# A change to a kernel

A Trainium2 kernel in raw Bass. Each change is traced through the code before it is run; then its result is given, and at the end why.

## The inputs

The reference program's inputs, by name, type and shape:

~~~text
L0_attn_x: float32 [1, 2048, 128]
L0_attn_in_proj_w: float32 [772, 128]
L0_attn_conv_w: float32 [512, 4]
L0_attn_conv_b: float32 [512]
L0_attn_dt_bias: float32 [4]
L0_attn_A_log: float32 [4]
L0_attn_D: float32 [4]
L0_attn_norm_w: float32 [256]
L0_attn_out_proj_w: float32 [128, 256]
L0_attn_ln_w: float32 [128]
L0_attn_ln_b: float32 [128]
L0_ffn_wqkv: float32 [2, 128, 1536]
L0_ffn_q_scale: float32 [2, 64]
L0_ffn_k_scale: float32 [2, 64]
L0_ffn_wo: float32 [2, 512, 128]
L0_ffn_ln_g: float32 [2, 128]
L0_ffn_ln_b: float32 [2, 128]
L0_ffn_w1: float32 [2, 128, 682]
L0_ffn_b1: float32 [2, 682]
L0_ffn_w2: float32 [2, 341, 128]
L0_ffn_b2: float32 [2, 128]
L1_attn_w_down_q: float32 [64, 128]
L1_attn_w_down_kv: float32 [64, 128]
L1_attn_w_up_q: float32 [1024, 64]
L1_attn_w_up_k: float32 [1024, 64]
L1_attn_w_up_v: float32 [1024, 64]
L1_attn_w_out: float32 [128, 1024]
L1_attn_ln_scale: float32 [128]
L1_attn_ln_bias: float32 [128]
L1_ffn_input_ids: int32 [2, 64]
L1_ffn_gate_w: float32 [16, 128]
L1_ffn_gate_b: float32 [16]
L1_ffn_w13: float32 [16, 128, 128]
L1_ffn_w2: float32 [16, 128, 64]
L1_ffn_w13_s: float32 [128, 128]
L1_ffn_w2_s: float32 [128, 64]
~~~

## The kernel

This version passes the check below. Parts that the changes do not touch are left out, as marked.

~~~python
import concourse.bass as bass
from concourse import mybir
from concourse.alu_op_type import AluOpType as ALU
from contextlib import ExitStack
import numpy as np
F32 = mybir.dt.float32
F32R = mybir.dt.float32r
BF16 = mybir.dt.bfloat16
ACT = mybir.ActivationFunctionType
AX = mybir.AxisListType
P = 128
D = 128
S = 2048
T = S // P
CH = 512
NC = S // CH
EPS = 1e-5
class Chain:
    def __init__(self, eng, sem):
        self.eng, self.sem, self.n = eng, sem, 0
    def __call__(self, ins):
        self.n += 1
        ins.then_inc(self.sem, 1)
        self.eng.wait_ge(self.sem, self.n)
class Space:
# ... lines 26 to 33 left out
    def sb(self, name, shape, dt=F32):
        return self.stack.enter_context(self.nc.sbuf_tensor(f"{self.name}.{name}", shape, dt))
    def ps(self, name, shape, dt=F32):
        return self.stack.enter_context(self.nc.psum_tensor(f"{self.name}_{name}", shape, dt))
    def sem(self, name):
        holder = self.nc.semaphore(f"{self.name}_{name}")
        sem = holder.__enter__()
        Space.used.append((holder, sem))
        return sem
def clear_semaphores(nc):
    with nc.Block() as block:
        @block.gpsimd
        def _(pool):
            for _, sem in Space.used:
                pool.sem_clear(sem)
    while Space.used:
        Space.used.pop()[0].__exit__(None, None, None)
def normalise(nc, name, src, dst, scale=None, shift=None, residual=None):
    with Space(nc, name) as sp:
        stats = sp.sb("stats", [P, T, 6])
        moments = sp.sb("moments", [P, T, 2])
        spread = sp.sb("spread", [P, T])
        eps = sp.sb("eps", [P, 1])
        order, var_ready, std_ready = sp.sem("order"), sp.sem("var"), sp.sem("std")
        scaled, eps_ready, shifted = sp.sem("scaled"), sp.sem("eps_ready"), sp.sem("shifted")
        with nc.Block() as block:
            @block.vector
            def _(dve):
                nc.vector.memset(eps[:], EPS).then_inc(eps_ready, 1)
                for t in range(T):
                    nc.vector.bn_stats(stats[:, t], src[:, t]).then_inc(order, 1)
                for t in range(T):
                    dve.wait_ge(order, t + 1)
# ... lines 67 to 69 left out
                link = Chain(dve, order)
# ... lines 71 to 77 left out
                else:
                    for t in range(T):
                        nc.vector.scalar_tensor_tensor(out=dst[:, t], in0=src[:, t], scalar=moments[:, t, 0:1],
                                                       in1=scale, op0=ALU.subtract, op1=ALU.mult).then_inc(scaled, 1)
# ... lines 82 to 86 left out
            if scale is not None:
                @block.gpsimd
                def _(pool):
                    nc.gpsimd.tensor_tensor(residual[:], residual[:], shift.unsqueeze(1).broadcast_to([P, T, D]),
                                            ALU.add).then_inc(shifted, 1)
            @block.scalar
            def _(act):
                act.wait_ge(eps_ready, 1)
                act.wait_ge(var_ready, 1)
                nc.scalar.activation(spread[:], moments[:, :, 1], ACT.Sqrt,
                                     bias=eps[:, 0:1]).then_inc(std_ready, 1)
HEADS_S, HEAD_S, STATE = 4, 64, 128
INNER = HEADS_S * HEAD_S
TAPS = 4
def state_space(nc, dram, const, x_tok, out_tok):
    ident, upto, after, ones = const["ident"], const["upto"], const["after"], const["ones"]
    HP = HEADS_S * P
    with Space(nc, "ss") as sp:
        w_xbc = sp.sb("w_xbc", [P, 4 * P])
        w_zdt = sp.sb("w_zdt", [P, INNER + HEADS_S])
        conv_w = sp.sb("conv_w", [P, 4, TAPS])
        conv_b = sp.sb("conv_b", [P, 4])
        rows = sp.sb("rows", [P, 3 * HEADS_S + 2 * D])
        norm_w = sp.sb("norm_w", [P, 2])
        w_out = sp.sb("w_out", [P, 2, D])
        xbc = sp.sb("xbc", [P, 4, S])
        gate = sp.sb("gate", [P, T, INNER])
        dt = sp.sb("dt", [P, T, HEADS_S])
        decay = sp.sb("decay", [P, T, HEADS_S])
# ... lines 116 to 122 stand in the diff
            proj = sa.ps("proj", [P, 4, CH])
            zdt = sa.ps("zdt", [P, 2, CH])
            turn_done, xT_ready, pads = sa.sem("turn_done"), sa.sem("xT_ready"), sa.sem("pads")
            proj_done, raw_ready, conv_done = sa.sem("proj_done"), sa.sem("raw_ready"), sa.sem("conv_done")
            zdt_done, z_read, order = sa.sem("zdt_done"), sa.sem("z_read"), sa.sem("order")
            with nc.Block() as block:
                @block.sync
                def _(sync):
                    for dst, src in ((w_xbc, "w_xbc"), (w_zdt, "w_zdt"), (conv_w, "conv_w"), (conv_b, "conv_b"),
                                     (rows, "ss_rows"), (norm_w, "norm_w"), (w_out, "w_out_s")):
                        sync.dma_start(dst[:], dram[src]).then_inc(w_loaded, 16)
                @block.gpsimd
                def _(pool):
                    nc.gpsimd.memset(raw[:, :, 0:TAPS - 1], 0.0).then_inc(pads, 1)
                @block.tensor
                def _(pe):
                    pe.wait_ge(const["x_loaded"], 16)
                    pe.wait_ge(const["loaded"], const["count"])
                    for g in range(NC):
                        if g >= 2:
                            pe.wait_ge(xT_ready, g - 1)
                        for k in range(4):
                            ins = nc.tensor.transpose(turned[:, g % 2, k * P:(k + 1) * P], x_tok[:, 4 * g + k],
# ... lines 146 to 158 stand in the diff
                            if n >= 4:
# ... lines 160 to 165 stand in the diff
                        act.wait_ge(turn_done, g + 1)
                        nc.scalar.activation(xT[:, g * CH:(g + 1) * CH], turned[:, g % 2], ACT.Copy)\
                            .then_inc(xT_ready, 1)
# ... lines 169 to 180 stand in the diff
                            n = ct * NC + c
# ... lines 182 to 262 stand in the diff
            return ap.unsqueeze(2).broadcast_to([P, HEADS_S, width])
        with Space(nc, "ssc") as sc:
            xb = sc.sb("xb", [P, 2, 3 * P])
            steps = sc.sb("steps", [P, 2, HP])
            fade = sc.sb("fade", [P, 2, HP])
            gram = sc.sb("gram", [P, 2, P])
            mix = sc.sb("mix", [P, 2, HP])
            x_dt = sc.sb("x_dt", [P, 2, INNER])
            x_st = sc.sb("x_st", [P, 2, INNER])
            x_sk = sc.sb("x_sk", [P, 2, INNER])
            state = sc.sb("state", [P, 2, INNER])
            y = sc.sb("y", [P, INNER])
            turned = sc.ps("turned", [P, 2, CH])
            between = sc.ps("between", [P, 2, CH])
            y_ps = sc.ps("y_ps", [P, 2, CH])
# ... lines 278 to 284 stand in the diff
                @block.tensor
                def _(pe):
                    def front(c):
                        cols = slice(c * P, (c + 1) * P)
                        if c >= 2:
                            pe.wait_ge(m["xb_ready"], c - 1)
                            pe.wait_ge(m["fade_ready"], c - 1)
                        for k in range(3):
                            nc.tensor.transpose(turned[:, c % 2, k * P:(k + 1) * P], xbc[:, k, cols], ident[:])
# ... lines 294 to 297 left out
                        nc.tensor.matmul(between[:, c % 2], after[:], steps[:, c % 2], start=True, stop=True)\
                            .then_inc(m["front"], 1)
                    front(0)
                    for c in range(T):
# ... lines 302 to 305 left out
                        if c >= 2:
                            pe.wait_ge(m["y_read"], c - 1)
                        for h in range(HEADS_S):
                            nc.tensor.matmul(y_ps[:, c % 2, h * HEAD_S:(h + 1) * HEAD_S],
                                             mix[:, c % 2, h * P:(h + 1) * P],
                                             x_dt[:, c % 2, h * HEAD_S:(h + 1) * HEAD_S], start=True, stop=True)
                        pe.wait_ge(m["state_ready"], c + 1)
                        nc.tensor.matmul(y_ps[:, c % 2, INNER:], xbc[:, 3, c * P:(c + 1) * P], state[:, c % 2],
                                         start=True, stop=True).then_inc(m["y_done"], 1)
                        nc.tensor.matmul(st_ps[:, 0:INNER], xb[:, c % 2, INNER:], x_st[:, c % 2],
                                         start=True, stop=True).then_inc(m["st_done"], 1)
                @block.gpsimd
                def _(pool):
                    def steps_of(c):
                        if c >= 2:
                            pool.wait_ge(m["front"], c - 1)
                        nc.gpsimd.tensor_tensor(steps[:, c % 2].rearrange(h4, h=HEADS_S),
                                                upto[:].unsqueeze(1).broadcast_to([P, HEADS_S, P]),
                                                per_head(decay[:, c], P), ALU.mult).then_inc(m["steps_ready"], 1)
                    nc.gpsimd.memset(state[:, 0], 0.0).then_inc(m["state_ready"], 1)
                    steps_of(0)
                    for c in range(T):
                        if c + 1 < T:
                            steps_of(c + 1)
                        pool.wait_ge(m["xb_ready"], c + 1)
                        if c >= 2:
                            pool.wait_ge(m["st_done"], c - 1)
                            pool.wait_ge(m["gated"], c - 1)
                        x = xb[:, c % 2, 0:INNER].rearrange(h4, h=HEADS_S)
                        for dst, by in ((x_dt, dt[:, c]), (x_sk, skip), (x_st, dt_after[:, c])):
                            ins = nc.gpsimd.tensor_tensor(dst[:, c % 2].rearrange(h4, h=HEADS_S), x, per_head(by),
                                                          ALU.mult)
# ... lines 338 to 343 stand in the diff
                            act.wait_ge(m["st_done"], c - 1)
                            act.wait_ge(m["x_ready"], c - 1)
                        nc.scalar.activation(xb[:, c % 2], turned[:, c % 2, 0:3 * P], ACT.Copy)\
                            .then_inc(m["xb_ready"], 1)
# ... lines 348 to 353 stand in the diff
                    def mixes(c):
                        dve.wait_ge(m["front"], c + 1)
                        nc.vector.tensor_tensor(gram[:, c % 2], gs_ps[:, 0:P], upto[:], ALU.mult)\
                            .then_inc(m["gram_ready"], 1)
                        dve.wait_ge(m["gram_ready"], c + 1)
                        dve.wait_ge(m["fade_ready"], c + 1)
                        if c >= 2:
                            dve.wait_ge(m["y_done"], c - 1)
                        nc.vector.tensor_tensor(mix[:, c % 2].rearrange(h4, h=HEADS_S),
                                                fade[:, c % 2].rearrange(h4, h=HEADS_S),
                                                gram[:, c % 2].unsqueeze(1).broadcast_to([P, HEADS_S, P]), ALU.mult)\
                            .then_inc(m["mix_ready"], 1)
                    mixes(0)
# ... lines 367 to 381 stand in the diff
                                                     y_ps[:, c % 2, INNER:].rearrange(h4, h=HEADS_S),
                                                     per_head(grow_upto[:, c]), ALU.mult))
                        nc.vector.tensor_tensor(y[:], y[:], y_ps[:, c % 2, 0:INNER], ALU.add).then_inc(m["y_read"], 1)
                        dve.wait_ge(m["y_read"], c + 1)
# ... lines 386 to 400 stand in the diff
                    def turn(t):
                        if t >= 2:
                            pe.wait_ge(m["yT_ready"], t - 1)
                        for k in range(2):
                            ins = nc.tensor.transpose(turned[:, t % 2, k * P:(k + 1) * P], gate[:, t, k * P:(k + 1) * P],
                                                      ident[:])
                        ins.then_inc(m["turn_done"], 1)
                    turn(0)
                    for t in range(T):
# ... lines 410 to 433 stand in the diff
                        nc.scalar.activation(yT[:, t % 2], turned[:, t % 2, 0:INNER], ACT.Copy)\
                            .then_inc(m["yT_ready"], 1)
# ... lines 436 to 447 stand in the diff
    normalise(nc, "n0", out_tok, out_tok)
    clear_semaphores(nc)
DEPTH = 2
HEADS_L, HEAD_L, WINDOW = 8, 64, 64
INNER_L = HEADS_L * HEAD_L
PAIRS = HEADS_L // 2
KEYS = WINDOW + P
HIDDEN = 341
# ... lines 456 to 461 left out
def attention_layer(nc, dram, const, tables, layer, src, dst):
    with Space(nc, f"la{layer}") as sp:
# ... lines 464 to 470 left out
def project_qkv(nc, dram, const, tables, layer, src, wo, qkT, v, inverse):
    ident, plain_turns, wqkv, rows = const["ident"], tables["turns"], tables["wqkv"], tables["rows"]
    LAG = 3
    SLOTS = LAG + 1
    QK = 2 * INNER_L
    with Space(nc, f"lp{layer}") as s:
# ... lines 477 to 479 left out
        square = s.sb("square", [P, 2, QK])
        rotated = s.sb("rotated", [P, SLOTS, QK])
        crossed = s.sb("crossed", [P, 2, QK])
        turned = s.ps("turned", [P, 2, CH])
        qk_ps = s.ps("qk_ps", [P, 2, 2, CH])
        v_ps = s.ps("v_ps", [P, 2, CH])
        m = {n: s.sem(n) for n in ("turn_done", "low_ready", "high_ready", "zeroed", "qk_done", "v_done", "v_read",
# ... lines 487 to 497 left out
        with nc.Block() as block:
            @block.sync
            def _(sync):
                sync.dma_start(wo[:], dram[f"wo{layer}"]).then_inc(m["wo_loaded"], 16)
                sync.wait_ge(m["wo_loaded"], 16)
            @block.tensor
            def _(pe):
# ... lines 505 to 511 left out
                def project(t):
                    h = hT[:, t * P:(t + 1) * P]
                    pe.wait_ge(m["low_ready"], t // 4 + 1)
                    pe.wait_ge(m["high_ready"], t // 4 + 1)
                    if t >= 2:
                        pe.wait_ge(m["square_ready"], t - 1)
                        pe.wait_ge(m["sin_done"], t - 1)
                    for k in range(2):
                        ins = nc.tensor.matmul(qk_ps[:, t % 2, k], h, wqkv[:, cols(k)], start=True, stop=True)
                    ins.then_inc(m["qk_done"], 1)
                    if t >= 2:
                        pe.wait_ge(m["v_read"], t - 1)
                    nc.tensor.matmul(v_ps[:, t % 2], h, wqkv[:, cols(2)], start=True, stop=True)\
                        .then_inc(m["v_done"], 1)
# ... lines 526 to 549 left out
            def _(act):
                def take_low(g):
                    act.wait_ge(m["turn_done"], g + 1)
                    nc.scalar.activation(hT[0:64, cols(g)], turned[0:64, g % 2], ACT.Copy).then_inc(m["low_ready"], 1)
# ... lines 554 to 559 left out
                def root(t):
                    act.wait_ge(m["clipped"], t + 1)
                    nc.scalar.activation(inverse[:, t], inverse[:, t], ACT.Sqrt).then_inc(m["root_ready"], 1)
                def take_v(t):
                    act.wait_ge(m["v_done"], t + 1)
                    nc.scalar.activation(v[:, t], v_ps[:, t % 2], ACT.Copy).then_inc(m["v_read"], 1)
# ... lines 566 to 585 left out
            def _(dve):
# ... lines 587 to 592 left out
                def cosines(t):
# ... lines 594 to 597 left out
                    nc.vector.tensor_tensor(by_head(rotated[:, t % SLOTS]), heads_of(t), angles(t, 0, 0, HEAD_L),
                                            ALU.mult).then_inc(m["cos_done"], 1)
# ... lines 600 to 608 left out
                def norms(t):
                    dve.wait_ge(m["square_ready"], t + 1)
                    nc.vector.tensor_reduce(inverse[:, t], square[:, t % 2].rearrange("p (h d) -> p h d", d=HEAD_L), AX.X,
                                            ALU.add).then_inc(m["summed"], 1)
# ... lines 613 to 632 left out
            def _(pool):
# ... lines 634 to 636 left out
                for g in range(NC):
                    tiles = slice(4 * g, 4 * g + 4)
                    nc.gpsimd.tensor_tensor(turns[:, tiles], plain_turns[:, tiles], by_angle, ALU.mult)\
                        .then_inc(m["turns_ready"], 1)
                def add(t):
# ... lines 642 to 644 left out
                    nc.gpsimd.tensor_tensor(both, both, crossed[:, t % 2], ALU.add).then_inc(m["added"], 1)
                def scale_keys(t):
# ... lines 647 to 649 left out
                    nc.gpsimd.tensor_tensor(keys, keys, inverse[:, t, HEADS_L:].unsqueeze(2)
                                            .broadcast_to([P, HEADS_L, HEAD_L]), ALU.mult).then_inc(m["scaled"], 1)
# ... lines 652 to 656 left out
def attend_local(nc, const, layer, band, qkT, v, inverse, wo, src, dst):
    ident = const["ident"]
    HH = HEADS_L // 2
    U = 2 * T
    W = 2 * P
    SLOTS = 3
    with Space(nc, f"lt{layer}") as s:
        probs = s.sb("probs", [P, SLOTS, HH, W])
        before = s.sb("before", [P, 2, HH * P])
        own = s.sb("own", [P, 2, HH * P])
        most = s.sb("most", [P, 2, HH])
        bias = s.sb("bias", [P, 2, HH])
        total = s.sb("total", [P, SLOTS, HH])
# ... lines 670 to 673 left out
        prod = s.ps("prod", [P, CH])
        names = ["zeroed", "sim_done", "max_ready", "bias_ready", "exp_done", "recip_ready", "probs_ready",
                 "turn_done", "own_ready", "before_ready", "o_done", "oT_ready", "prod_done", "added"]
        m = {n: s.sem(n) for n in names}
        def first_key(u):
            return WINDOW if u < 2 else 0
        with nc.Block() as block:
# ... lines 681 to 747 left out
            def _(pool):
                nc.gpsimd.memset(probs[:, :, :, 0:P], 0.0).then_inc(m["zeroed"], 1)
                for u in range(U):
                    slot = u % SLOTS
                    pool.wait_ge(m["recip_ready"], u + 1)
                    p = probs[:, slot, :, WINDOW:]
                    nc.gpsimd.tensor_tensor(p, p, total[:, slot].unsqueeze(2).broadcast_to([P, HH, KEYS]),
                                            ALU.mult).then_inc(m["probs_ready"], 1)
            @block.scalar
            def _(act):
                act.wait_ge(m["zeroed"], 1)
                def exps(u):
# ... lines 760 to 764 left out
                    for b in range(2):
                        for k in range(2):
                            slot = 2 * b + k
                            head = half * HH + 2 * k + b
                            ins = nc.scalar.activation(probs[:, u % SLOTS, slot, WINDOW + lo:],
                                                       sim[:, u % 2, b, k * KEYS + lo:(k + 1) * KEYS], ACT.Exp,
                                                       scale=inverse[:, t, head:head + 1],
                                                       bias=bias[:, u % 2, slot:slot + 1],
                                                       accum_out=total[:, u % SLOTS, slot:slot + 1])
# ... lines 774 to 785 left out
            def _(dve):
                def biases(u):
# ... lines 788 to 794 left out
                    nc.vector.scalar_tensor_tensor(out=bias[:, u % 2].rearrange("p (b k) -> p b k", b=2),
# ... lines 796 to 798 left out
                                                   op0=ALU.mult, op1=ALU.mult).then_inc(m["bias_ready"], 1)
                def invert(u):
                    dve.wait_ge(m["exp_done"], u + 1)
                    nc.vector.reciprocal(total[:, u % SLOTS], total[:, u % SLOTS]).then_inc(m["recip_ready"], 1)
# ... lines 803 to 811 left out
                for u in range(U + 3):
# ... lines 813 to 818 left out
                    if u >= 4 and u % 2 == 0:
                        t = (u - 4) // 2
                        dve.wait_ge(m["prod_done"], t + 1)
                        nc.vector.tensor_tensor(dst[:, t], prod[:, 0:D], src[:, t], ALU.add).then_inc(m["added"], 1)
def feed_forward(nc, dram, const, tables, layer, x):
# ... lines 824 to 826 left out
    with Space(nc, f"ff{layer}") as sp:
# ... lines 828 to 836 left out
        stats = sp.sb("stats", [P, T, 6])
        moments = sp.sb("moments", [P, T, 2])
        spread = sp.sb("spread", [P, T])
        eps = sp.sb("eps", [P, 1])
        warm = sp.sb("warm", [P, 1])
        loaded = sp.sem("loaded")
        with Space(nc, f"fp{layer}") as s:
            turned = s.ps("turned", [P, 2, CH])
            a_ps = s.ps("a_ps", [P, 2, CH])
            g_ps = s.ps("g_ps", [P, 2, CH])
            prod = s.ps("prod", [P, 2, CH])
            m = {n: s.sem(n) for n in ("turn_done", "hT_ready", "a_done", "g_done", "gelu_ready", "hidden_ready",
# ... lines 849 to 854 left out
            with nc.Block() as block:
                @block.sync
                def _(sync):
                    for d, n in ((norm, "ffn_norm"), (w1, "w1"), (b1, "b1"), (w2, "w2"), (b2, "b2")):
                        sync.dma_start(d[:], dram[f"{n}{layer}"]).then_inc(loaded, 16)
                    if layer + 1 < DEPTH:
                        load_projection(sync, dram, tables, layer + 1)
                @block.gpsimd
                def _(pool):
                    for g in range(NC):
                        tiles = slice(4 * g, 4 * g + 4)
                        nc.gpsimd.tensor_copy(h[:, tiles, 0:HALF], x[:, tiles, 0:HALF]).then_inc(m["half_ready"], 1)
                    pool.wait_ge(loaded, 5 * 16)
                    pool.wait_ge(m["shift_done"], NC)
                    pool.wait_ge(m["half_ready"], NC)
                    pool.wait_ge(m["h_ready"], NC)
                    for g in range(NC):
                        tiles = slice(4 * g, 4 * g + 4)
                        nc.gpsimd.tensor_tensor(x[:, tiles], x[:, tiles], b2[:].unsqueeze(1).broadcast_to([P, 4, D]),
                                                ALU.add).then_inc(m["biased"], 1)
# ... lines 875 to 923 left out
                def _(act):
# ... lines 925 to 932 left out
                    for g in range(NC):
                        tiles = slice(4 * g, 4 * g + 4)
# ... lines 935 to 946 left out
                def _(dve):
# ... lines 948 to 958 left out
                    def centre(g):
                        tiles = slice(4 * g, 4 * g + 4)
# ... lines 961 to 979 left out
                    def add(t):
# ... lines 981 to 1016 left out
                def _(sync):
                    load_projection(sync, dram, tables, 0)
                    sync.dma_start(band32[:], dram["band"]).then_inc(got, 16)
                    sync.dma_start(tables["turns"][:], dram["turns"]).then_inc(tables["loaded"], 16)
                @block.gpsimd
                def _(pool):
                    nc.gpsimd.memset(tables["moved"][:, 0:1], 0.0)
                    nc.gpsimd.memset(tables["moved"][:, P + 1:], 0.0)
                    nc.gpsimd.tensor_copy(tables["moved"][:, 1:P + 1], const["ident"][:])
                @block.vector
                def _(dve):
                    dve.wait_ge(got, 16)
                    nc.vector.tensor_copy(tables["band"][:], band32[:])
# ... lines 1030 to 1034 left out
            def _(dve):
                nc.vector.tensor_tensor(x[:], x[:], cur[:], ALU.add)
    normalise(nc, "n1", x, x)
HEADS_G, HEAD_G, LATENT = 16, 64, 64
# ... lines 1039 to 1041 left out
RT = 4
QH = QW // 2
# ... lines 1044 to 1047 left out
def latent_attention(nc, dram, const, x, acc):
# ... lines 1049 to 1052 left out
    with Space(nc, "g") as sp:
# ... lines 1054 to 1058 left out
        with Space(nc, "ga") as s:
# ... lines 1060 to 1064 left out
            turned = s.ps("turned", [P, 2, CH])
# ... lines 1066 to 1072 left out
                def _(sync):
                    for d, n in ((norm, "g_norm"), (w_down, "w_down"), (w_v, "w_v"), (w_o, "w_o")):
                        sync.dma_start(d[:], dram[n]).then_inc(m["loaded"], 16)
                    sync.dma_start(waves[:], dram["g_waves"]).then_inc(waves_loaded, 16)
# ... lines 1077 to 1130 left out
                def _(pool):
                    nc.gpsimd.memset(mixers[:, 0:2], 0.0)
# ... lines 1133 to 1142 left out
        bias = sp.sb("bias", [P, 2])
        sums = sp.sb("sums", [P, 2, RT, 2])
# ... lines 1145 to 1150 left out
        turned = sp.ps("turned", [P, CH])
# ... lines 1152 to 1215 left out
            def _(pool):
                nc.gpsimd.memset(near[:], 0.0).then_inc(m["zeroed"], 1)
                for n in range(PIECES):
                    pool.wait_ge(m["first_free"], 2 * n + 2)
                    nc.gpsimd.tensor_tensor(cos_part[:, n % 2], cos_part[:, n % 2], sin_part[:, n % 2], ALU.add)\
                        .then_inc(m["roped"], 1)
                nc.gpsimd.memset(zero[:], 0.0)
                nc.gpsimd.memset(mixed[:], 0.0)
                nc.gpsimd.memset(sums[:], 1.0)
                nc.gpsimd.memset(recip[:], 1.0)
            @block.tensor
            def _(pe):
                pe.wait_ge(w_loaded[0], 16)
                for n in range(PIECES):
                    kind, c_ = n % 2, n // 2
                    for swap in range(2):
                        use = 2 * n + swap
                        if use >= 4:
                            pe.wait_ge(m["first_free"], use - 3)
                        projected(score[:, use % 4], 0, kind, swap, slice(c_ * CH, (c_ + 1) * CH))\
                            .then_inc(m["first_full"], 1)
# ... lines 1237 to 1263 left out
            def _(act):
                for n in range(PIECES):
                    kind, c_ = n % 2, n // 2
                    act.wait_ge(m["roped"], n + 1)
                    if kind == 0 and c_:
                        act.wait_ge(m["k_loaded"], 64 * c_)
                    nc.scalar.activation(first_part(n, 0), cos_part[:, n % 2], ACT.Copy)\
                        .then_inc(m["high_ready"], 1)
# ... lines 1272 to 1301 left out
        def exps(act, slot, w, r, count):
            act.wait_ge(m["bias_ready"], count)
            for k in range(2):
                nc.scalar.activation(probs[:, slot, k * 2 * CH:(k + 1) * 2 * CH],
                                     score[:, 2 * k:2 * k + 2].rearrange("p b n -> p (b n)"), ACT.Exp,
                                     bias=bias[:, slot:slot + 1],
                                     accum_out=sums[:, w, r, k:k + 1]).then_inc(m["exp_done"], 1)
# ... lines 1309 to 1362 left out
        def make_parts(pool, g, j, at, half, kind):
            n = 3 * (2 * half + kind)
            both = raw[:, kind]
            total = both[:, 0:QH]
# ... lines 1367 to 1370 left out
            nc.gpsimd.tensor_tensor(total, total, both[:, QH:], ALU.add).then_inc(m["order"], 1)
# ... lines 1372 to 1378 left out
            nc.gpsimd.tensor_tensor(high, total, zero[:].broadcast_to([P, QH]), ALU.add).then_inc(m["order"], 1)
# ... lines 1380 to 1565 left out
def experts(nc, dram, const, x):
    ident = const["ident"]
    E = EXPERTS
    with Space(nc, "e") as sp:
        xT = sp.sb("xT", [P, S])
# ... lines 1571 to 1577 left out
        with Space(nc, "ea") as s:
# ... lines 1579 to 1588 left out
            total = s.sb("total", [P, T])
            comb = s.sb("comb", [P, T, 64])
            turned = s.ps("turned", [P, 2, CH])
# ... lines 1592 to 1595 left out
            with nc.Block() as block:
                @block.sync
                def _(sync):
                    for d, n in ((router, "router"), (rows, "router_bias"), (lower, "lower"), (copy32, "head_copy")):
                        sync.dma_start(d[:], dram[n]).then_inc(m["loaded"], 16)
                    for d, n in ((w_gate, "w_gate"), (w_up, "w_up_e"), (w_down, "w_down_e")):
                        sync.dma_start(d[:], dram[n]).then_inc(w_loaded, 16)
# ... lines 1603 to 1622 left out
                def _(act):
                    for g in range(NC):
                        act.wait_ge(m["turn_done"], g + 1)
                        nc.scalar.activation(xT[:, g * CH:(g + 1) * CH], turned[:, g % 2], ACT.Copy)\
                            .then_inc(m["xT_ready"], 1)
                    act.wait_ge(m["score_done"], 1)
                    nc.scalar.activation(score[:].rearrange("p t e -> p (t e)"), score_ps[:, 0:T * E], ACT.Sigmoid)\
                        .then_inc(m["score_ready"], 1)
                @block.gpsimd
                def _(pool):
                    nc.gpsimd.memset(comb[:], 0.0).then_inc(m["zeroed"], 1)
                @block.vector
                def _(dve):
                    link = Chain(dve, m["order"])
# ... lines 1637 to 1667 left out
        with Space(nc, "eb") as s:
            hidden = s.sb("hidden", [P, GROUPS, S])
            gated = s.sb("gated", [P, 2, CH])
# ... lines 1671 to 1673 left out
            prod = s.ps("prod", [P, 2, CH])
            m = {n: s.sem(n) for n in ("g_done", "u_done", "silu_ready", "mult_done", "hidden_ready", "prod_done",
                                       "added")}
            with nc.Block() as block:
# ... lines 1678 to 1706 left out
                def _(act):
                    for n in range(NC * GROUPS):
                        act.wait_ge(m["g_done"], n + 1)
                        if n >= 2:
                            act.wait_ge(m["mult_done"], n - 1)
                        nc.scalar.activation(gated[:, n % 2], g_ps[:, n % 2], ACT.Silu).then_inc(m["silu_ready"], 1)
                @block.vector
                def _(dve):
# ... lines 1715 to 1730 left out
                    def add(t):
# ... lines 1732 to 1741 left out
def build(nc, dram, out, stages=4):
    with Space(nc, "top") as top:
# ... lines 1744 to 1746 left out
        const["x_loaded"], const["loaded"] = nc.alloc_semaphore("x_loaded"), nc.alloc_semaphore("consts_loaded")
        const["count"] = 3 * 16
        stored = nc.alloc_semaphore("stored")
        Space.used = []
        with nc.Block() as block:
            @block.sync
            def _(sync):
                sync.dma_start(x_tok[:], dram["x"].rearrange("(t p) d -> p t d", p=P)).then_inc(const["x_loaded"], 16)
                for n in ("ident", "upto", "after"):
                    sync.dma_start(const[n][:], dram[n]).then_inc(const["loaded"], 16)
            @block.vector
            def _(dve):
                nc.vector.memset(const["ones"][:], 1.0)
                dve.wait_ge(const["loaded"], const["count"])
                nc.vector.tensor_copy(const["ident16"][:], const["ident"][:])
# ... lines 1762 to 1773 left out
                def _(sync):
                    sync.dma_start(out.rearrange("(t p) d -> p t d", p=P), last[:]).then_inc(stored, 16)
                    sync.wait_ge(stored, 16)
def _layout(i):
# ... lines 1778 to 1799 left out
    scale = base[None].astype(np.float64) ** power[:, None]
# ... lines 1801 to 1830 left out
    order = np.r_[0:HEAD_G:2, 1:HEAD_G:2]
    turned = np.r_[1:HEAD_G:2, 0:HEAD_G:2]
# ... lines 1833 to 1868 left out
~~~

## The check

Each version is built for the chip and then run in the instruction-level simulator with its race detector on. The run must end, and the outputs must be finite and agree with the reference within bounds. A version can fail by a data race, a semaphore race, a deadlock, NaN or inf, wrong values, a read of memory that it has not written, or a refusal by the build. The simulator fills memory that was never written with NaN and refuses most reads of bytes that still belong to an earlier tile.

## Change 1, to the kernel above

~~~diff
--- before.py
+++ after.py
@@ -116,7 +116,19 @@
         w_loaded = sp.sem("w_loaded")
         dt_bias, a_log, skip = rows[:, 0:4], rows[:, 4:8], rows[:, 8:12]
         ln_w, ln_b = rows[:, 12:12 + D], rows[:, 12 + D:12 + 2 * D]
+        DECAY_MIN = -200.0
+        HT = T * HEADS_S
+        grow = sp.sb("grow", [P, 3, HT])
+        dt_after = sp.sb("dt_after", [P, T, HEADS_S])
         with Space(nc, "ssa") as sa:
+            size = sa.sb("size", [P, T, HEADS_S])
+            top = sa.sb("top", [P, T, HEADS_S])
+            a_exp = sa.sb("a_exp", [P, HEADS_S])
+            e = sa.sb("e", [P, T, HEADS_S])
+            u = sa.sb("u", [P, T, HEADS_S])
+            lu = sa.sb("lu", [P, T, HEADS_S])
+            d_v, d_a, dt_read, sums_done, grown = (sa.sem("d_v"), sa.sem("d_a"), sa.sem("dt_read"),
+                                                   sa.sem("sums_done"), sa.sem("grown"))
             xT = sa.sb("xT", [P, S])
             raw = sa.sb("raw", [P, 2, TAPS - 1 + S])
             turned = sa.ps("turned", [P, 2, CH])
@@ -146,13 +158,7 @@
                                                       ident[:])
                         ins.then_inc(turn_done, 1)
                     pe.wait_ge(w_loaded, 7 * 16)
-                    for ct in range(4):
-                        if ct == 2:
-                            for t in range(T):
-                                if t >= 2:
-                                    pe.wait_ge(z_read, t - 1)
-                                nc.tensor.matmul(zdt[:, t % 2, 0:INNER + HEADS_S], xT[:, t * P:(t + 1) * P], w_zdt[:],
-                                                 start=True, stop=True).then_inc(zdt_done, 1)
+                    def project(ct):
                         for c in range(NC):
                             n = ct * NC + c
                             pe.wait_ge(xT_ready, c + 1)
@@ -160,6 +166,23 @@
                                 pe.wait_ge(raw_ready, n - 3)
                             nc.tensor.matmul(proj[:, n % 4], w_xbc[:, ct * P:(ct + 1) * P],
                                              xT[:, c * CH:(c + 1) * CH], start=True, stop=True).then_inc(proj_done, 1)
+                    def gates(tiles):
+                        for t in tiles:
+                            if t >= 2:
+                                pe.wait_ge(z_read, t - 1)
+                            nc.tensor.matmul(zdt[:, t % 2, 0:INNER + HEADS_S], xT[:, t * P:(t + 1) * P], w_zdt[:],
+                                             start=True, stop=True).then_inc(zdt_done, 1)
+                    project(0)
+                    project(1)
+                    gates(range(0, 8))
+                    project(2)
+                    gates(range(8, T))
+                    project(3)
+                    pe.wait_ge(d_v, 3)
+                    flat = decay[:].rearrange("p t h -> p (t h)")
+                    for k, mask in enumerate((upto, after, ones)):
+                        ins = nc.tensor.matmul(turned[:, 0, k * HT:(k + 1) * HT], mask[:], flat, start=True, stop=True)
+                    ins.then_inc(sums_done, 1)
                 @block.scalar
                 def _(act):
                     for g in range(NC):
@@ -169,12 +192,7 @@
                     def silu(ct):
                         act.wait_ge(conv_done, ct + 1)
                         nc.scalar.activation(xbc[:, ct], xbc[:, ct], ACT.Silu, bias=conv_b[:, ct:ct + 1])
-                    for ct in range(4):
-                        if ct == 2:
-                            for t in range(T):
-                                act.wait_ge(zdt_done, t + 1)
-                                nc.scalar.activation(dt[:, t], zdt[:, t % 2, INNER:INNER + HEADS_S], ACT.Copy)
-                                nc.scalar.activation(gate[:, t], zdt[:, t % 2, 0:INNER], ACT.Silu).then_inc(z_read, 1)
+                    def raws(ct):
                         if ct >= 2:
                             act.wait_ge(conv_done, ct - 1)
                         for c in range(NC):
@@ -182,81 +200,78 @@
                             act.wait_ge(proj_done, n + 1)
                             nc.scalar.activation(raw[:, ct % 2, TAPS - 1 + c * CH:TAPS - 1 + (c + 1) * CH],
                                                  proj[:, n % 4], ACT.Copy).then_inc(raw_ready, 1)
-                        if ct:
-                            silu(ct - 1)
+                    def gates(tiles):
+                        for t in tiles:
+                            act.wait_ge(zdt_done, t + 1)
+                            nc.scalar.activation(dt[:, t], zdt[:, t % 2, INNER:INNER + HEADS_S], ACT.Copy)\
+                                .then_inc(dt_read, 1)
+                            nc.scalar.activation(gate[:, t], zdt[:, t % 2, 0:INNER], ACT.Silu).then_inc(z_read, 1)
+                    raws(0)
+                    raws(1)
+                    gates(range(0, 8))
+                    raws(2)
+                    gates(range(8, T))
+                    raws(3)
+                    silu(0)
+                    silu(1)
+                    silu(2)
+                    nc.scalar.activation(a_exp[:], a_log, ACT.Exp).then_inc(d_a, 1)
+                    act.wait_ge(d_v, 1)
+                    nc.scalar.activation(e[:], size[:], ACT.Exp, scale=-1.0).then_inc(d_a, 1)
+                    act.wait_ge(d_v, 2)
+                    nc.scalar.activation(lu[:], u[:], ACT.Ln).then_inc(d_a, 1)
+                    act.wait_ge(sums_done, 1)
+                    nc.scalar.activation(grow[:], turned[:, 0, 0:3 * HT].rearrange("p (k n) -> p k n", k=3), ACT.Exp)\
+                        .then_inc(grown, 1)
                     silu(3)
                 @block.vector
                 def _(dve):
                     link = Chain(dve, order)
                     dve.wait_ge(pads, 1)
                     dve.wait_ge(w_loaded, 7 * 16)
-                    for ct in range(4):
+                    def conv(ct, middle=None):
+                        middle = middle or {}
                         dve.wait_ge(raw_ready, NC * (ct + 1))
                         link(nc.vector.tensor_scalar(xbc[:, ct], raw[:, ct % 2, 0:S], conv_w[:, ct, 0:1], None,
                                                      ALU.mult))
                         for k in range(1, TAPS):
+                            if k in middle:
+                                middle[k]()
                             ins = nc.vector.scalar_tensor_tensor(out=xbc[:, ct], in0=raw[:, ct % 2, k:k + S],
                                                                  scalar=conv_w[:, ct, k:k + 1], in1=xbc[:, ct],
                                                                  op0=ALU.mult, op1=ALU.add)
                             if k < TAPS - 1:
                                 link(ins)
                         ins.then_inc(conv_done, 1)
-        DECAY_MIN = -200.0
-        HT = T * HEADS_S
-        grow = sp.sb("grow", [P, 3, HT])
-        dt_after = sp.sb("dt_after", [P, T, HEADS_S])
-        with Space(nc, "ssb") as sb_:
-            size = sb_.sb("size", [P, T, HEADS_S])
-            top = sb_.sb("top", [P, T, HEADS_S])
-            a_exp = sb_.sb("a_exp", [P, HEADS_S])
-            e = sb_.sb("e", [P, T, HEADS_S])
-            u = sb_.sb("u", [P, T, HEADS_S])
-            lu = sb_.sb("lu", [P, T, HEADS_S])
-            sums = sb_.ps("sums", [P, CH])
-            d_v, d_a, order, sums_done, grown = (sb_.sem("d_v"), sb_.sem("d_a"), sb_.sem("order"),
-                                                 sb_.sem("sums_done"), sb_.sem("grown"))
-            with nc.Block() as block:
-                @block.vector
-                def _(dve):
-                    link = Chain(dve, order)
-                    link(nc.vector.tensor_tensor(dt[:], dt[:], dt_bias.unsqueeze(1).broadcast_to([P, T, HEADS_S]),
-                                                 ALU.add))
-                    link(nc.vector.scalar_tensor_tensor(out=size[:], in0=dt[:], scalar=-1.0, in1=dt[:], op0=ALU.mult,
-                                                        op1=ALU.max))
-                    nc.vector.tensor_scalar(top[:], dt[:], 0.0, None, ALU.max).then_inc(d_v, 1)
-                    dve.wait_ge(d_a, 2)
-                    link(nc.vector.tensor_scalar(u[:], e[:], 1.0, None, ALU.add))
-                    nc.vector.scalar_tensor_tensor(out=e[:], in0=u[:], scalar=-1.0, in1=e[:], op0=ALU.add,
-                                                   op1=ALU.subtract).then_inc(d_v, 1)
-                    dve.wait_ge(d_a, 3)
-                    dve.wait_ge(d_v, 2)
-                    link(nc.vector.tensor_tensor(lu[:], lu[:], e[:], ALU.subtract))
-                    link(nc.vector.tensor_tensor(dt[:], top[:], lu[:], ALU.add))
-                    link(nc.vector.tensor_tensor(decay[:], dt[:],
-                                                 a_exp[:].unsqueeze(1).broadcast_to([P, T, HEADS_S]), ALU.mult))
-                    nc.vector.tensor_scalar(decay[:], decay[:], -1.0, DECAY_MIN, ALU.mult, ALU.max).then_inc(d_v, 1)
+                    def sizes():
+                        dve.wait_ge(dt_read, T)
+                        link(nc.vector.tensor_tensor(dt[:], dt[:], dt_bias.unsqueeze(1).broadcast_to([P, T, HEADS_S]),
+                                                     ALU.add))
+                        link(nc.vector.scalar_tensor_tensor(out=size[:], in0=dt[:], scalar=-1.0, in1=dt[:],
+                                                            op0=ALU.mult, op1=ALU.max))
+                        nc.vector.tensor_scalar(top[:], dt[:], 0.0, None, ALU.max).then_inc(d_v, 1)
+                    def tails():
+                        dve.wait_ge(d_a, 2)
+                        link(nc.vector.tensor_scalar(u[:], e[:], 1.0, None, ALU.add))
+                        nc.vector.scalar_tensor_tensor(out=e[:], in0=u[:], scalar=-1.0, in1=e[:], op0=ALU.add,
+                                                       op1=ALU.subtract).then_inc(d_v, 1)
+                    def decays():
+                        dve.wait_ge(d_a, 3)
+                        dve.wait_ge(d_v, 2)
+                        link(nc.vector.tensor_tensor(lu[:], lu[:], e[:], ALU.subtract))
+                        link(nc.vector.tensor_tensor(dt[:], top[:], lu[:], ALU.add))
+                        link(nc.vector.tensor_tensor(decay[:], dt[:],
+                                                     a_exp[:].unsqueeze(1).broadcast_to([P, T, HEADS_S]), ALU.mult))
+                        nc.vector.tensor_scalar(decay[:], decay[:], -1.0, DECAY_MIN, ALU.mult, ALU.max).then_inc(d_v, 1)
+                    conv(0)
+                    conv(1)
+                    conv(2, {3: sizes})
+                    conv(3, {2: tails, 3: decays})
+                    for k in range(2):
+                        nc.vector.tensor_scalar(w_out[:, k], w_out[:, k], norm_w[:, k:k + 1], None, ALU.mult)
                     dve.wait_ge(grown, 1)
                     nc.vector.tensor_tensor(dt_after[:], dt[:], grow[:, 1].rearrange("p (t h) -> p t h", h=HEADS_S),
                                             ALU.mult)
-                    for k in range(2):
-                        nc.vector.tensor_scalar(w_out[:, k], w_out[:, k], norm_w[:, k:k + 1], None, ALU.mult)
-                @block.scalar
-                def _(act):
-                    nc.scalar.activation(a_exp[:], a_log, ACT.Exp).then_inc(d_a, 1)
-                    act.wait_ge(d_v, 1)
-                    nc.scalar.activation(e[:], size[:], ACT.Exp, scale=-1.0).then_inc(d_a, 1)
-                    act.wait_ge(d_v, 2)
-                    nc.scalar.activation(lu[:], u[:], ACT.Ln).then_inc(d_a, 1)
-                    act.wait_ge(sums_done, 1)
-                    nc.scalar.activation(grow[:], sums[:, 0:3 * HT].rearrange("p (k n) -> p k n", k=3), ACT.Exp)\
-                        .then_inc(grown, 1)
-                @block.tensor
-                def _(pe):
-                    pe.wait_ge(d_v, 3)
-                    flat = decay[:].rearrange("p t h -> p (t h)")
-                    for k, mask in enumerate((upto, after, ones)):
-                        ins = nc.tensor.matmul(sums[:, k * HT:(k + 1) * HT], mask[:], flat, start=True, stop=True)
-                    ins.then_inc(sums_done, 1)
         grow_upto = grow[:, 0].rearrange("p (t h) -> p t h", h=HEADS_S)
         grow_all = grow[:, 2].rearrange("p (t h) -> p t h", h=HEADS_S)
         def per_head(ap, width=HEAD_S):
@@ -278,7 +293,7 @@
             gs_ps = sc.ps("gs_ps", [P, CH])
             st_ps = sc.ps("st_ps", [P, CH])
             names = ["steps_ready", "front", "xb_ready", "fade_ready", "gram_ready", "mix_ready", "x_ready",
-                     "y_done", "st_done", "state_ready", "y_read", "dve", "gated"]
+                     "y_done", "st_done", "state_ready", "y_read", "dve", "gated", "state_scaled"]
             m = {n: sc.sem(n) for n in names}
             h4 = "p (h q) -> p h q"
             with nc.Block() as block:
@@ -338,6 +353,14 @@
                         ins.then_inc(m["x_ready"], 1)
                 @block.scalar
                 def _(act):
+                    def scale_state(c):
+                        act.wait_ge(m["state_ready"], c + 1)
+                        if c >= 1:
+                            act.wait_ge(m["y_done"], c)
+                        for h in range(HEADS_S):
+                            part = slice(h * HEAD_S, (h + 1) * HEAD_S)
+                            nc.scalar.activation(state[:, (c + 1) % 2, part], state[:, c % 2, part], ACT.Copy,
+                                                 scale=grow_all[:, c, h:h + 1]).then_inc(m["state_scaled"], 1)
                     for c in range(T):
                         act.wait_ge(m["front"], c + 1)
                         if c >= 2:
@@ -348,6 +371,8 @@
                         if c >= 2:
                             act.wait_ge(m["mix_ready"], c - 1)
                         nc.scalar.activation(fade[:, c % 2], between[:, c % 2], ACT.Exp).then_inc(m["fade_ready"], 1)
+                        if c >= 1:
+                            scale_state(c - 1)
                 @block.vector
                 def _(dve):
                     link = Chain(dve, m["dve"])
@@ -367,15 +392,12 @@
                     for c in range(T):
                         if c + 1 < T:
                             mixes(c + 1)
-                        dve.wait_ge(m["state_ready"], c + 1)
-                        nxt = state[:, (c + 1) % 2]
-                        if c >= 1:
-                            dve.wait_ge(m["y_done"], c)
-                        link(nc.vector.tensor_tensor(nxt.rearrange(h4, h=HEADS_S),
-                                                     state[:, c % 2].rearrange(h4, h=HEADS_S),
-                                                     per_head(grow_all[:, c]), ALU.mult))
-                        dve.wait_ge(m["st_done"], c + 1)
-                        nc.vector.tensor_tensor(nxt, nxt, st_ps[:, 0:INNER], ALU.add).then_inc(m["state_ready"], 1)
+                        if c + 1 < T:
+                            nxt = state[:, (c + 1) % 2]
+                            dve.wait_ge(m["state_scaled"], HEADS_S * (c + 1))
+                            dve.wait_ge(m["st_done"], c + 1)
+                            nc.vector.tensor_tensor(nxt, nxt, st_ps[:, 0:INNER], ALU.add)\
+                                .then_inc(m["state_ready"], 1)
                         dve.wait_ge(m["y_done"], c + 1)
                         dve.wait_ge(m["x_ready"], c + 1)
                         link(nc.vector.tensor_tensor(y[:].rearrange(h4, h=HEADS_S),
@@ -386,15 +408,17 @@
                         link(nc.vector.tensor_tensor(y[:], y[:], x_sk[:, c % 2], ALU.add))
                         nc.vector.tensor_tensor(gate[:, c], gate[:, c], y[:], ALU.mult).then_inc(m["gated"], 1)
         with Space(nc, "ssd") as sd:
-            square = sd.sb("square", [P, INNER])
+            stats = sd.sb("stats", [P, T, 6])
+            moments = sd.sb("moments", [P, T, 2])
             total = sd.sb("total", [P, T])
             rms = sd.sb("rms", [P, T])
             yT = sd.sb("yT", [P, 2, INNER])
             eps = sd.sb("eps", [P, 1])
             turned = sd.ps("turned", [P, 2, CH])
-            prod = sd.ps("prod", [P, 2, CH])
+            PROD = 6
+            prod = sd.ps("prod", [P, PROD, CH])
             m = {n: sd.sem(n) for n in ("turn_done", "yT_ready", "prod_done", "out_ready", "total_ready", "rms_ready",
-                                        "order", "eps_ready", "sq")}
+                                        "order", "eps_ready", "mean_sq")}
             with nc.Block() as block:
                 @block.tensor
                 def _(pe):
@@ -410,24 +434,20 @@
                         if t + 1 < T:
                             turn(t + 1)
                         pe.wait_ge(m["yT_ready"], t + 1)
-                        if t >= 2:
-                            pe.wait_ge(m["out_ready"], t - 1)
+                        if t >= PROD:
+                            pe.wait_ge(m["out_ready"], t - PROD + 1)
                         for k in range(2):
-                            ins = nc.tensor.matmul(prod[:, t % 2, 0:D], yT[:, t % 2, k * P:(k + 1) * P], w_out[:, k],
+                            ins = nc.tensor.matmul(prod[:, t % PROD, 0:D], yT[:, t % 2, k * P:(k + 1) * P], w_out[:, k],
                                                    start=(k == 0), stop=(k == 1))
                         ins.then_inc(m["prod_done"], 1)
                 @block.scalar
                 def _(act):
                     for t in range(T):
-                        if t:
-                            act.wait_ge(m["sq"], t)
-                        nc.scalar.activation(square[:], gate[:, t], ACT.Square, accum_out=total[:, t:t + 1])\
-                            .then_inc(m["sq"], 1)
-                    act.wait_ge(m["sq"], T)
-                    act.wait_ge(m["eps_ready"], 1)
-                    nc.scalar.activation(rms[:], total[:], ACT.Sqrt, bias=eps[:, 0:1], scale=1.0 / INNER)\
-                        .then_inc(m["total_ready"], 1)
-                    for t in range(T):
+                        if t == PROD:
+                            act.wait_ge(m["eps_ready"], 1)
+                            act.wait_ge(m["mean_sq"], 1)
+                            nc.scalar.activation(rms[:], total[:], ACT.Sqrt, bias=eps[:, 0:1])\
+                                .then_inc(m["total_ready"], 1)
                         act.wait_ge(m["turn_done"], t + 1)
                         if t >= 2:
                             act.wait_ge(m["prod_done"], t - 1)
@@ -436,12 +456,22 @@
                 @block.vector
                 def _(dve):
                     nc.vector.memset(eps[:], EPS).then_inc(m["eps_ready"], 1)
+                    for t in range(T):
+                        nc.vector.bn_stats(stats[:, t], gate[:, t]).then_inc(m["order"], 1)
+                    for t in range(T):
+                        dve.wait_ge(m["order"], t + 1)
+                        ins = nc.vector.bn_aggr(moments[:, t], stats[:, t])
+                    link = Chain(dve, m["order"])
+                    link.n = T
+                    link(ins)
+                    link(nc.vector.tensor_tensor(total[:], moments[:, :, 0], moments[:, :, 0], ALU.mult))
+                    nc.vector.tensor_tensor(total[:], total[:], moments[:, :, 1], ALU.add).then_inc(m["mean_sq"], 1)
                     dve.wait_ge(m["total_ready"], 1)
                     nc.vector.reciprocal(rms[:], rms[:]).then_inc(m["rms_ready"], 1)
                     dve.wait_ge(m["rms_ready"], 1)
                     for t in range(T):
                         dve.wait_ge(m["prod_done"], t + 1)
-                        nc.vector.scalar_tensor_tensor(out=out_tok[:, t], in0=prod[:, t % 2, 0:D],
+                        nc.vector.scalar_tensor_tensor(out=out_tok[:, t], in0=prod[:, t % PROD, 0:D],
                                                        scalar=rms[:, t:t + 1], in1=x_tok[:, t], op0=ALU.mult,
                                                        op1=ALU.add).then_inc(m["out_ready"], 1)
         normalise(nc, "ssn", out_tok, out_tok, ln_w, ln_b, x_tok)
~~~

### Trace

1. Hunks in order.
 - `ssa` gains `size`, `top`, `a_exp`, `e`, `u`, `lu` and semaphores `d_v`, `d_a`, `dt_read`, `sums_done`, `grown`; `grow` and `dt_after` are allocated earlier.
 - PE: `project` and `gates` are split, and the mask sums now go to `turned[:, 0]`.
 - ACT: `raws`, `gates`, `silu`, then the Exp/Ln chain.
 - DVE: `conv` with `middle` hooks. Block `ssb` and its PSUM `sums` vanish.
 - Scan: ACT `scale_state` and semaphore `state_scaled`; DVE keeps only the add and drops the last state.
 - `ssd`: bn statistics replace Square, `prod` has 6 slots, and the root moves to t == 6.

2. Space. `ssa` PSUM is `turned` 2 + `proj` 4 + `zdt` 2 = 8 banks, the limit, with `sums` gone. `ssd` is 2 + 6 = 8. The new SBUF tiles in `ssa` are about 256 bytes each per partition, so growth is small.

3. Does the three-engine order in `ssa` close a cycle? ACT `raws(0)` and `raws(1)` wait only on `proj_done`. PE n=4 needs `raw_ready` 1 and n=7 needs 4. `gates(0..7)` ping-pongs on `zdt_done`/`z_read`. ACT `raws(2)` waits `conv_done` 1, which DVE gives after `raw_ready` 4. PE n=11 needs `raw_ready` 8. `gates(8..15)` then brings `dt_read` to 16. DVE `conv(2)` starts at `raw_ready` 12, and `sizes` at k=3 waits `dt_read` 16; ACT reaches that before `raws(3)`, which waits `conv_done` 2 and then `proj_done`. No cycle up to here.

4. Tail of that chain. `silu(2)` waits `conv_done` 3, given at the end of `conv(2)`, after `sizes` has raised `d_v` to 1. ACT raises `d_a` to 1 (`a_exp`) and 2 (`e`). `conv(3)` starts at `raw_ready` 16, which `raws(3)` gave before the silus. `tails` waits `d_a` 2 and raises `d_v` to 2; ACT Ln raises `d_a` to 3; `decays` raises `d_v` to 3; PE sums; ACT `grow`; DVE finishes conv k=3, giving `conv_done` 4 for `silu(3)`. Everything moves.

5. Are the moved reads ordered? ACT reads `a_log` without its own `w_loaded` wait. It has already met `proj_done`, and PE issued those matmuls after `pe.wait_ge(w_loaded, 7 * 16)`, so the order is transitive. DVE writes `dt` only after all 16 `dt_read`. `top` and `e` are covered by `d_v` 2, `u` by its link, `a_exp` by `d_a` 3. The k=1 or k=2 convolution step before each hook is linked, so resuming reads finished `xbc`.

6. Is `turned[:, 0]` still being read when the sums land? Its last occupant is g=2. `project` waited `xT_ready` up to 4, so ACT has read both banks. The columns are 3 × 64 = 192 of 512. The three `start=True` groups use disjoint columns; the Trainium skill's PSUM page says `first_mm` clears bits and not data, and none of the groups accumulates later.

7. Scan counts. `scale_state(c)` runs for c = 0..14 and gives 4 × 15 = 60 increments; DVE waits 4(c+1), up to 60 at c=14. `state_ready` is 1 + 15 = 16, and PE's last wait is 16. The destination slot at c=1 is slot 0, read by PE's y matmul of chunk 0; `act.wait_ge(m["y_done"], c)` with c=1 covers it. Slot 1 at c=0 has no former user. ACT's own earlier read of the slot precedes the `state_ready` it awaits.

8. Could the scan stall? At ACT trip c, `scale_state(c-1)` needs `state_ready` c, from DVE's add of c-2, which needs the scaling done in trip c-1. Before that, DVE's `mixes(c-1)` needs `fade_ready` c, also from ACT trip c-1. In trip c, `fade(c)` precedes the scaling, so DVE's `mixes(c)` in its trip c-1 is served before it waits `state_scaled` 4c. Where `front(c+1)` is issued lies in omitted lines, which the diff does not alter.

9. `st_ps` has one bank. PE's product c follows `state_ready` c+1, meaning the add of c-1 has read the bank. The product of c=15 is never read, and no later state is needed.

10. A wait vanished with the linked state multiply. `y[:]` is rewritten at trip c while `gate[:, c-1]` read it. For c ≤ 14, `mixes(c+1)` waits on its own `gram_ready`, raised by a later DVE instruction. At c=15 neither the mixes nor the add runs, and `x_ready` 16 implies only `gated` 14. So the read of `y` by trip 14's multiply and trip 15's write are ordered by the DVE queue alone. Is that a hazard? It is write-after-read on one engine: the Trainium skill's VectorE page says the next op does not start until the pipe empties, and its warning concerns reading a fresh result. The earlier reads have been consumed by then. A detector that demanded a semaphore here would object, so this stays the residual risk.

11. Operands of `scale_state`: `grow_all[:, c, h:h+1]` is a [P, 1] fp32 pointer scale, which ACTIVATE takes. The parts are 64 columns, h = 0..3, covering 256.

12. `ssd` values. Mean squared plus variance is the mean square, so dropping `scale=1.0 / INNER` is consistent. Each bn_stats takes 256 elements. `order` reaches 16, and `link.n = T` makes the waits 17 and 18. Earlier bn_aggr instructions precede the awaited one in DVE's strict FIFO.

13. `ssd` progress. ACT t=0..5 need `prod_done` up to 4, and PE t < 6 waits no `out_ready`. At t=6 ACT waits `mean_sq`, which DVE gives with no outside wait, and then raises `total_ready` before copying. PE t=6 waits `out_ready` 1, freeing slot 0; t=15 waits 10, which is out 9 in slot 9 % 6 = 3 = 15 % 6. Banks match.

14. Weighing: no wait lacks its increments, and no buffer is read before its writer. The riskiest new access is `state[:, (c + 1) % 2, part]` written by ACT, closed by `act.wait_ge(m["y_done"], c)`. The one bare spot is the last `y` rewrite, held by queue order as write-after-read. A pass is the likelier forecast, with a data race as the alternative.

Verdict before the run: it passes the check (chance of passing: 82 in 100).

### Result

The version failed with a data race.

~~~text
RaceCondition: Single-core race (core 0)
WRITE(ssc.y) without proper synchronization with prior op READ(ssc.y) which is DVE instruction #137, but this WRITE is only synchronized with DVE instructions through #136.
Prior Instruction I-1251 : DVE TensorTensor wait:S[ssc_dve]>=30 out=[dt.float32@ss.gate_set+3584:[[4096, 128], [1, 256]]] in=[dt.float32@ss.gate_set+3584:[[4096, 128], [1, 256]], dt.float32@ssc.y_set:[[256, 128], [1, 256]]] op=AluOpType.mult  update:S[ssc_gated]++1
Current Instruction I-1254 : DVE TensorTensor wait:S[ssc_x_ready]>=16 out=[dt.float32@ssc.y_set:[[256, 128], [1, 256]]] in=[dt.float32@ssc_y_ps_set+768:[[1024, 128], [1, 256]], dt.float32@ss.grow_set+60:[[192, 128], [1, 4], [0, 64]]] op=AluOpType.mult  update:S[ssc_dve]++1
~~~

## Trying a fix

Step 10's residual risk: prior I-1251 is trip 14's `gate` multiply (`ssc.gated`, DVE #137), current I-1254 trip 15's first `y[:]` write. `S[ssc_dve]>=30` reaches only #136, so the write needs `gated` 15; waiting directly there covers every trip.

~~~diff
--- before.py
+++ after.py
@@ -399,4 +399,6 @@
                             nc.vector.tensor_tensor(nxt, nxt, st_ps[:, 0:INNER], ALU.add)\
                                 .then_inc(m["state_ready"], 1)
+                        if c >= 1:
+                            dve.wait_ge(m["gated"], c)
                         dve.wait_ge(m["y_done"], c + 1)
                         dve.wait_ge(m["x_ready"], c + 1)
~~~

At trip c exactly c multiplies have raised `gated`, so the wait can always be met, and the read of `y` has finished before the rewrite. The next increment follows the wait, and the Pool queue's waits on `gated` keep their counts. No buffer or bank is added. The state hand-off recounts cleanly, as do the six slots of `prod`. What remains is a later fault in `ssd`, hidden because the run stopped in the scan. Chance of passing: 90 in 100.

The patched version passed the check.

The run confirms that `dve.wait_ge(m["gated"], c)` clears the reported pair and that no later fault in `ssd` was hidden; the patched version was not run on a chip. The patch cures the fault. In trips 1 to 14 the new wait is already met through `gram_ready`, so at c = 15 alone it adds order. It gives up no part of change 1, and the printed code shows no other place to mend.

## Why change 1 failed

The rule is the race detector's: a VectorE compute instruction's rewrite such as this one must be synchronised with the last read of its buffer, also on one engine. Before change 1 the linked multiply by `per_head(grow_all[:, c])` put a `Chain` wait between the two in every trip. Chip harm is not shown by this run: the stale results that the Trainium skill's VectorE page measures are those of a read after a write, and this pair is a write after a read.

The trace in hindsight. Step 10 reached the exact pair and the right counts. It then closed the place with "the next op does not start until the pipe empties". The VectorE page goes on to say that a next op which is not held starts earlier, and the step left that out. By the page's model an instruction is held on a change of start quadrant. Nothing of the kind shows here: `y`, `gate`, `grow` and `y_ps` all span 128 partitions, so each starts in quadrant 0. "The earlier reads have been consumed by then" was therefore assumed.

The step also wrote that a detector demanding a semaphore would object, and the check runs with a race detector. Step 10 nevertheless ranked the spot as residual, and step 14 took it as held by queue order. The scan's DVE code otherwise waits on DVE's own semaphores between its dependent instructions, and the only unguarded trip was c = 15. That was enough to forecast a data race before the run. The counts of steps 7 and 13 hold, and the patched version passed with them unchanged. Step 2's "about 256 bytes each" is wrong for `a_exp`, which takes 16 bytes per partition; nothing turns on it.

To carry over. When a linked instruction is removed or guarded out of a loop, run the last trip, where the guards skip bodies, and check that every rewrite of a buffer such as `y` still comes after a semaphore wait or an explicit drain that covers its last read, also a read by the same engine. A wait on a later compute instruction of that engine covers it too, as `gram_ready` does in trips 1 to 14. Queue order alone did not satisfy this check.
